# Finer column pieces for the last row tile's accumulate and store, and a reordered far-edge loop on the vector engine

A Trainium2 kernel in raw Bass, reviewed for correctness before it was run.

## The reference

~~~python
import numpy as np
import jax
import jax.numpy as jnp
def _softmax(x, axis=-1):
    return jax.nn.softmax(x, axis=axis)
def _gelu(x):
    return jax.nn.gelu(x, approximate=True)
def _silu(x):
    return jax.nn.silu(x)
def _sigmoid(x):
    return jax.nn.sigmoid(x)
def _layernorm(x, axis=-1, eps=1e-05):
    m = jnp.mean(x, axis=axis, keepdims=True)
    v = jnp.var(x, axis=axis, keepdims=True)
    return (x - m) / jnp.sqrt(v + eps)
def _scatter_add(tgt, idx, src, axis=0):
    return tgt.at[idx].add(src)
def _segment_sum(src, seg, n):
    return jax.ops.segment_sum(src, seg, n)
kernel_name = 'mk_gnn_ffn_d1_gnn_r16_893932'
def setup_inputs(seed: int=0):
    np.random.seed(seed)
    _w = jnp.asarray
    def _rec_inputs():
        import jax
        import jax.numpy as jnp
        _gk = jax.random.key(seed)
        x = -0.0003019 + 1 * jax.random.normal(jax.random.fold_in(_gk, 1), (625, 1024), jnp.float32)
        src = jax.random.randint(jax.random.fold_in(_gk, 2), (20000,), 0, 625, jnp.int32)
        dst = jax.random.randint(jax.random.fold_in(_gk, 3), (20000,), 0, 625, jnp.int32)
        _o = jnp.argsort(dst, stable=True)
        src = src[_o]
        dst = dst[_o]
        edge_type_2 = jax.random.randint(jax.random.fold_in(_gk, 12), (20000,), 0, 2, jnp.int32)
        return (x, src, dst, edge_type_2)
    x, src, dst, edge_type_2 = _rec_inputs()
    def _L0_gnn_setup():
        import jax, jax.numpy as jnp
        import numpy as np
        D_MODEL = 1024
        D_FF = 286
        NUM_REL = 2
        EPS = 1e-06
        def t5_layer_norm(x, weight):
            var = jnp.mean(jnp.square(x.astype(jnp.float32)), axis=-1, keepdims=True)
            return weight * (x * jax.lax.rsqrt(var + EPS))
        def rgcn_conv(x, edge_index, edge_type, W_rel, W_root, bias):
            N = x.shape[0]
            src, dst = (edge_index[0], edge_index[1])
            h_src = x[src]
            out = x @ W_root + bias
            for r in range(NUM_REL):
                w = (edge_type == r).astype(x.dtype)
                msg = h_src @ W_rel[r] * w[:, None]
                sums = jax.ops.segment_sum(msg, dst, num_segments=N)
                cnt = jax.ops.segment_sum(w, dst, num_segments=N)
                out = out + sums / jnp.maximum(cnt, 1.0)[:, None]
            return out
        key = jax.random.key(seed)
        ks = jax.random.split(key, 8)
        N, E = (1250, 20000)
        hidden_states = jax.random.normal(ks[0], (N, D_MODEL), dtype=jnp.float32)
        edge_index = jax.random.randint(ks[1], (2, E), 0, N, dtype=jnp.int64)
        edge_type = jax.random.randint(ks[2], (E,), 0, NUM_REL, dtype=jnp.int64)
        ln_weight = jnp.ones((D_MODEL,), dtype=jnp.float32)
        W_rel = jax.random.normal(ks[3], (NUM_REL, D_MODEL, D_FF), dtype=jnp.float32) * (1.0 / np.sqrt(D_MODEL))
        W_root = jax.random.normal(ks[4], (D_MODEL, D_FF), dtype=jnp.float32) * (1.0 / np.sqrt(D_MODEL))
        conv_bias = jnp.zeros((D_FF,), dtype=jnp.float32)
        wo_weight = jax.random.normal(ks[5], (D_FF, D_MODEL), dtype=jnp.float32) * (1.0 / np.sqrt(D_FF))
        return {'hidden_states': hidden_states, 'edge_index': edge_index, 'edge_type': edge_type, 'ln_weight': ln_weight, 'W_rel': W_rel, 'W_root': W_root, 'conv_bias': conv_bias, 'wo_weight': wo_weight}
    _L0_gnn_all = _L0_gnn_setup()
    _L0_gnn_in = {k: v for k, v in _L0_gnn_all.items() if k in ('ln_weight', 'W_rel', 'W_root', 'conv_bias', 'wo_weight')}
    del _L0_gnn_all
    def _L0_ffn_setup():
        import jax, jax.numpy as jnp
        import numpy as np
        D_MODEL = 1024
        HIDDEN = 256
        NUM_EXPERTS = 8
        TOP_K = 2
        NUM_SHARED = 2
        def _gelu(x):
            return jax.nn.gelu(x, approximate=False)
        key = jax.random.key(seed)
        ks = jax.random.split(key, 12)
        s = 0.02
        return {'x': jax.random.normal(ks[0], (2, 128, D_MODEL), dtype=jnp.float32), 'rW': jax.random.normal(ks[1], (D_MODEL, NUM_EXPERTS), dtype=jnp.float32) * s, 'rb': jnp.zeros((NUM_EXPERTS,), dtype=jnp.float32), 'W1': jax.random.normal(ks[2], (NUM_EXPERTS, D_MODEL, HIDDEN), dtype=jnp.float32) * s, 'b1': jnp.zeros((NUM_EXPERTS, HIDDEN), dtype=jnp.float32), 'W2': jax.random.normal(ks[3], (NUM_EXPERTS, HIDDEN, D_MODEL), dtype=jnp.float32) * s, 'b2': jnp.zeros((NUM_EXPERTS, D_MODEL), dtype=jnp.float32), 'sW1': jax.random.normal(ks[4], (NUM_SHARED, D_MODEL, HIDDEN), dtype=jnp.float32) * s, 'sb1': jnp.zeros((NUM_SHARED, HIDDEN), dtype=jnp.float32), 'sW2': jax.random.normal(ks[5], (NUM_SHARED, HIDDEN, D_MODEL), dtype=jnp.float32) * s, 'sb2': jnp.zeros((NUM_SHARED, D_MODEL), dtype=jnp.float32)}
    _L0_ffn_all = _L0_ffn_setup()
    _L0_ffn_in = {k: v for k, v in _L0_ffn_all.items() if k in ('rW', 'rb', 'W1', 'b1', 'W2', 'b2', 'sW1', 'sb1', 'sW2', 'sb2')}
    del _L0_ffn_all
    return {'x': x, 'src': src, 'dst': dst, 'edge_type_2': edge_type_2, 'L0_gnn_ln_weight': _L0_gnn_in['ln_weight'], 'L0_gnn_W_rel': _L0_gnn_in['W_rel'], 'L0_gnn_W_root': _L0_gnn_in['W_root'], 'L0_gnn_conv_bias': _L0_gnn_in['conv_bias'], 'L0_gnn_wo_weight': _L0_gnn_in['wo_weight'], 'L0_ffn_rW': _L0_ffn_in['rW'], 'L0_ffn_rb': _L0_ffn_in['rb'], 'L0_ffn_W1': _L0_ffn_in['W1'], 'L0_ffn_b1': _L0_ffn_in['b1'], 'L0_ffn_W2': _L0_ffn_in['W2'], 'L0_ffn_b2': _L0_ffn_in['b2'], 'L0_ffn_sW1': _L0_ffn_in['sW1'], 'L0_ffn_sb1': _L0_ffn_in['sb1'], 'L0_ffn_sW2': _L0_ffn_in['sW2'], 'L0_ffn_sb2': _L0_ffn_in['sb2']}
def reference(x, src, dst, edge_type_2, L0_gnn_ln_weight, L0_gnn_W_rel, L0_gnn_W_root, L0_gnn_conv_bias, L0_gnn_wo_weight, L0_ffn_rW, L0_ffn_rb, L0_ffn_W1, L0_ffn_b1, L0_ffn_W2, L0_ffn_b2, L0_ffn_sW1, L0_ffn_sb1, L0_ffn_sW2, L0_ffn_sb2):
    import jax
    import jax.numpy as jnp
    def _L0_gnn_ref(hidden_states, edge_index, edge_type, ln_weight, W_rel, W_root, conv_bias, wo_weight):
        import jax, jax.numpy as jnp
        import numpy as np
        D_MODEL = 1024
        D_FF = 286
        NUM_REL = 2
        EPS = 1e-06
        def t5_layer_norm(x, weight):
            var = jnp.mean(jnp.square(x.astype(jnp.float32)), axis=-1, keepdims=True)
            return weight * (x * jax.lax.rsqrt(var + EPS))
        def rgcn_conv(x, edge_index, edge_type, W_rel, W_root, bias):
            N = x.shape[0]
            src, dst = (edge_index[0], edge_index[1])
            h_src = x[src]
            out = x @ W_root + bias
            for r in range(NUM_REL):
                w = (edge_type == r).astype(x.dtype)
                msg = h_src @ W_rel[r] * w[:, None]
                sums = jax.ops.segment_sum(msg, dst, num_segments=N)
                cnt = jax.ops.segment_sum(w, dst, num_segments=N)
                out = out + sums / jnp.maximum(cnt, 1.0)[:, None]
            return out
        norm_x = t5_layer_norm(hidden_states, ln_weight)
        y = jax.nn.elu(rgcn_conv(norm_x, edge_index, edge_type, W_rel, W_root, conv_bias))
        y = y @ wo_weight
        return hidden_states + y
    def _L0_ffn_ref(x, rW, rb, W1, b1, W2, b2, sW1, sb1, sW2, sb2):
        import jax, jax.numpy as jnp
        import numpy as np
        D_MODEL = 1024
        HIDDEN = 256
        NUM_EXPERTS = 8
        TOP_K = 2
        NUM_SHARED = 2
        def _gelu(x):
            return jax.nn.gelu(x, approximate=False)
        B, L, D = x.shape
        xf = x.reshape(-1, D)
        sh = _gelu(jnp.einsum('td,sdh->sth', xf, sW1) + sb1[:, None, :])
        shared = jnp.einsum('sth,shd->std', sh, sW2) + sb2[:, None, :]
        shared = shared.mean(axis=0)
        gates = xf @ rW + rb
        topk_vals, topk_idx = jax.lax.top_k(gates, TOP_K)
        topk_probs = jax.nn.softmax(topk_vals, axis=-1)
        onehot = topk_idx[:, :, None] == jnp.arange(NUM_EXPERTS)[None, None, :]
        w = jnp.sum(topk_probs[:, :, None] * onehot, axis=1)
        h = _gelu(jnp.einsum('td,edh->eth', xf, W1) + b1[:, None, :])
        y = jnp.einsum('eth,ehd->etd', h, W2) + b2[:, None, :]
        moe = jnp.einsum('te,etd->td', w, y)
        return (shared + moe).reshape(B, L, D)
    edge_index = jnp.stack([src, dst])
    x = x + _L0_gnn_ref(_layernorm(x, axis=-1), edge_index, edge_type_2, L0_gnn_ln_weight, L0_gnn_W_rel, L0_gnn_W_root, L0_gnn_conv_bias, L0_gnn_wo_weight)
    x = x + _L0_ffn_ref(_layernorm(x, axis=-1)[None], L0_ffn_rW, L0_ffn_rb, L0_ffn_W1, L0_ffn_b1, L0_ffn_W2, L0_ffn_b2, L0_ffn_sW1, L0_ffn_sb1, L0_ffn_sW2, L0_ffn_sb2)[0]
    return x
_drawn_inputs = setup_inputs
def setup_inputs(seed=0):
    import zlib
    import numpy as np
    out = dict(_drawn_inputs(seed))
    spreads = {'L0_gnn_ln_weight': (1.0, 0.2),
     'L0_gnn_conv_bias': (0.0, 0.1),
     'L0_ffn_rb': (0.0, 0.428),
     'L0_ffn_b1': (0.0, 0.8),
     'L0_ffn_b2': (0.0, 0.1),
     'L0_ffn_sb1': (0.0, 0.8),
     'L0_ffn_sb2': (0.0, 0.1)}
    factors = {}
    for name, (base, spread) in spreads.items():
        noise = np.random.default_rng([zlib.crc32(name.encode()), seed]).standard_normal(out[name].shape)
        drawn = base * np.exp(spread * noise) if base else spread * noise
        out[name] = jnp.asarray(drawn.astype(out[name].dtype))
    for name, factor in factors.items():
        out[name] = (out[name] * factor).astype(out[name].dtype)
    return out
~~~

## The kernel before

This version passed the check below.

Parts that the change does not touch are left out, as marked.

~~~python
import concourse.bass as bass
from concourse import mybir
from contextlib import ExitStack
F32 = mybir.dt.float32
F32R = mybir.dt.float32r
F16 = mybir.dt.float16
I32 = mybir.dt.int32
U32 = mybir.dt.uint32
ALU = mybir.AluOpType
ACT = mybir.ActivationFunctionType
AX = mybir.AxisListType
class Tally:
    def __init__(self, sem):
        self.sem, self.n, self.off = sem, 0, 0
    def mark(self, ins):
        ins.then_inc(self.sem, 1)
        self.n += 1
        return self.n + self.off
    def now(self):
        return self.n + self.off
def program(nc, x, src, dst, rel, ln_w, w_rel, w_root, conv_b, wo, rw, rb, w1, b1, w2, b2, sw1, sb1, sw2, sb2, out):
    N, D = x.shape
    E = src.shape[0]
    R, _, F = w_rel.shape
    NE, _, HID = w1.shape
    NS = sw1.shape[0]
    NX = NE + NS
    P = 128
    T = -(-N // P)
    rows = [min(P, N - t * P) for t in range(T)]
    KD = D // P
    KH = HID // P
    NP = 628
    NL = NP // 2
    CE = 125
    CG = 4
    EG = CG * CE
    G = E // EG
    assert G * EG == E
    assert G <= P
    WD = 20
    ND = N + WD
    NW = -(-N // WD)
    NM = T * R * WD
    assert NM <= 512 and NW * WD <= ND and P <= 256 and NM < 2048
    KF = F // P
    FT = F - KF * P
    T_GAP = 32
    TAIL = 2 * T_GAP + FT
    assert FT <= T_GAP and TAIL <= P
    DH = D // 2
    TOPK = 2
    NT = (TOPK * N + NE * (P - 1)) // P
    def row_parts(n):
        whole = n // 16 * 16
        return [(0, whole)] + ([(whole, n - whole)] if n > whole else [])
    ctx = ExitStack()
    with ctx:
        def sb(name, shape, dt=F32):
            return ctx.enter_context(nc.sbuf_tensor(name, shape, dt))
        def sem(name):
            return ctx.enter_context(nc.semaphore(name))
# ... lines 63 to 65 left out
        W_REL, W_ROOT, W_O = R * KD * F, KD * F, (2 * KF + 1) * D
        UNIT = KD * HID
        assert UNIT == KH * D
        arena_r = sb("arena_r", [P, 2 * (W_ROOT + W_REL) + (2 * KF + 2) * P], F32R)
        def cut(at, n):
            return arena_r[:, at:at + n]
        rel_at = 2 * W_ROOT
# ... lines 73 to 87 left out
        B_GAP = 32
        KB = 2 * B_GAP + NX
# ... lines 90 to 101 left out
        NCG = 6
        cg = [big[:, i * D:(i + 1) * D] for i in range(NCG)]
        assert 2 * UNIT == 4 * D
        SLOT = KD * F
# ... lines 106 to 110 left out
        NXN = 3
# ... lines 112 to 118 left out
        xrow = nc.dram_tensor("xrow", [N, D], F32).ap()
        yrow = nc.dram_tensor("yrow", [NT * P, D], F32).ap()
        HF = F + 2
# ... lines 122 to 128 left out
        N_SH, N_MH = 8, 5
# ... lines 130 to 149 left out
        EC = CG * G
# ... lines 151 to 160 left out
        NCOL = KD + NS * KH
# ... lines 162 to 227 left out
        ps = [ctx.enter_context(nc.psum_tensor(f"ps{i}", [P, 2, 512], F32)) for i in range(4)]
# ... lines 229 to 314 left out
        s_wt = sem("s_wt")
        s_wts = sem("s_wts")
        f_h = sem("f_h")
        f_g = sem("f_g")
# ... lines 319 to 323 left out
        s_sw2 = sem("s_stwo")
        s_xg = [sem(f"s_xg{i}") for i in range(2)]
        s_yd = [sem(f"s_yrow{i}") for i in range(2)]
        s_cg = [sem(f"s_cg{i}") for i in range(NCG)]
        r_t = sem("r_t")
        r_x = sem("r_x")
        r_u = sem("r_u")
        r_c = sem("r_c")
        r_h = sem("r_h")
        r_g = sem("r_g")
        r_hi = sem("r_hi")
        r_lo = sem("r_lo")
        r_w2hi = sem("r_wtwohi")
        r_w2lo = sem("r_wtwolo")
        r_d = sem("r_d")
        r_y = sem("r_y")
        f_y = sem("f_y")
        f_acc = sem("f_acc")
        s_out = sem("s_out")
        NG, NLN = 5, 3
        SW2_AT = (1, NT - 3)
        NLO = NG - 2
        U_SW1, U_SW2 = NLO, NLO + NS
        block = ctx.enter_context(nc.Block())
        @block.sync
        def _(sp):
            def load_x(t):
                for at, n in row_parts(rows[t]):
                    sp.dma_start(y_acc[at:at + n, t, :], x[t * P + at:t * P + at + n, :]).then_inc(s_x[t], 16)
            def raw_free(n):
                sp.wait_ge(s_wlo[n - 2], KD)
            def load_rel(n):
                sp.dma_start(slot[n].rearrange("p (k f) -> p k f", k=KD),
                             w_rel[n].rearrange("(k p) f -> p k f", p=P)).then_inc(s_raw[n], 16)
            load_x(0)
            load_x(1)
            load_rel(0)
            load_rel(1)
            for t in range(2, T):
                load_x(t)
            sp.dma_start(bias_row[:, :], conv_b.rearrange("(a n) -> a n", a=1).to_broadcast([P, F])).then_inc(s_convb, 16)
            raw_free(2)
            sp.dma_start(slot[0].rearrange("p (k f) -> p k f", k=KD),
                         w_root.rearrange("(k p) f -> p k f", p=P)).then_inc(s_raw[0], 16)
            sp.dma_start(rw_sb[:, :, :], rw.rearrange("(k p) e -> p k e", p=P)).then_inc(s_small, 16)
            sp.dma_start(rb_row[:, :], rb.rearrange("(a n) -> a n", a=1).to_broadcast([P, NE])).then_inc(s_small, 16)
            sp.wait_ge(s_xr, T)
            sp.dma_start(wo_raw, wo[0:KF * P, :].rearrange("(k p) n -> p k n", p=P)).then_inc(s_wo[0], 16)
            sp.wait_ge(s_tz, 1)
            for part in range(3):
                for at, n in row_parts(FT):
                    sp.dma_start(tail_raw[part * T_GAP + at:part * T_GAP + at + n],
                                 wo[KF * P + at:KF * P + at + n, :]).then_inc(s_wo[1], 16)
            sp.wait_ge(s_z, 1)
            for part in range(3):
                sp.dma_start(b2_raw[part * B_GAP:part * B_GAP + NE, :], b2).then_inc(s_b2, 16)
                sp.dma_start(b2_raw[part * B_GAP + NE:part * B_GAP + NX, :], sb2).then_inc(s_b2, 16)
            def keep_x3(t):
                sp.wait_ge(s_x3, t + 1)
                for at, n in row_parts(rows[t]):
                    sp.dma_start(xrow[t * P + at:t * P + at + n, :], x3[t % 2][at:at + n, :]).then_inc(s_x3d[t % 2], 16)
            def load_sw1(e):
                sp.dma_start(slot[1 - e][:, 0:UNIT].rearrange("p (k n) -> p k n", k=KD),
# ... lines 387 to 404 left out
            def load_first_w2(e):
                sp.wait_ge(s_lo, U_SW1 + NS - e)
                sp.dma_start(slot[e][:, 0:UNIT].rearrange("p (k n) -> p k n", k=KH), w2v[e]).then_inc(s_sp[e], 16)
            load_first_w1(0)
            keep_x3(3)
            load_first_w1(1)
            load_first_w2(1)
            keep_x3(4)
            load_sw2(0)
            load_first_w2(0)
            for e in range(2):
                sp.wait_ge(s_sp[e], 32)
            sp.wait_ge(s_tab, 1)
            for i in range(NT):
                e = sp.value_load(tab[0:1, 0, i:i + 1], min_val=0, max_val=NE - 1)
                new = sp.value_load(tab[0:1, 1, i:i + 1], min_val=0, max_val=1)
                ring = sp.value_load(tab[0:1, 2, i:i + 1], min_val=0, max_val=1)
                if i >= 2:
                    sp.wait_ge(r_u, i - 1)
                sp.dma_start(big[:, bass.ds(ring * UNIT, UNIT)].rearrange("p (k n) -> p k n", k=KD),
                             w1v[bass.ds(e, 1)].rearrange("e p k n -> (e p) k n"), cond=new).then_inc(s_w1[i % 2], 16)
                if i >= 2:
                    sp.wait_ge(r_w2lo, i - 1)
                sp.dma_start(raw[:, bass.ds(ring * SLOT, UNIT)].rearrange("p (k n) -> p k n", k=KH),
                             w2v[bass.ds(e, 1)].rearrange("e p k n -> (e p) k n"), cond=new).then_inc(s_w2[i % 2], 16)
                if i == SW2_AT[1] - 1:
                    load_sw2(1)
            for t in range(T):
                sp.wait_ge(f_acc, 4 * t + 4)
                for at, n in row_parts(rows[t]):
                    sp.dma_start(out[t * P + at:t * P + at + n, :], y_acc[at:at + n, t, :]).then_inc(s_out, 16)
            sp.wait_ge(s_out, 16 * sum(len(row_parts(r)) for r in rows))
        N_CONST, NZ = 18, 6
        def kf2(v, n):
            return v.rearrange("p (k n) -> p k n", k=n)
        gnn_units = [(kf2(slot[0], KD), rel_hl[0][:, 0], rel_hl[1][:, 0]),
                     (kf2(slot[1], KD), rel_hl[0][:, 1], rel_hl[1][:, 1]),
                     (kf2(slot[0], KD), root_hl[0], root_hl[1]),
                     (wo_raw, wo_hl[0], wo_hl[1]),
                     (tail_raw[2 * T_GAP:TAIL], wo_tail[2 * T_GAP:TAIL], wo_tail[2 * T_GAP:TAIL])]
        def unit_lo(eng, n):
            raw_v, hi_v, lo_v = gnn_units[n]
            eng.wait_ge(s_hi, n + 1 - NLN)
            eng.tensor_tensor(lo_v, raw_v, hi_v.bitcast(F32), ALU.subtract).then_inc(s_lo, 1)
        def weights_lo(eng, n):
            raw_v, hi_v, lo_v = gnn_units[n]
            for k in range(KD):
                eng.wait_ge(s_whi, n * KD + k + 1)
                ins = eng.scalar_tensor_tensor(lo_v[:, k], raw_v[:, k], col_t[:, k:k + 1], hi_v[:, k].bitcast(F32),
                                               ALU.mult, ALU.subtract)
                if n < 2:
                    ins.then_inc(s_wlo[n], 1)
            if n == 2:
                ins.then_inc(s_lo, 1)
        def far_loops(eng):
            return (eng.value_load(far_n[0:1, 0:1], min_val=1, max_val=NW),
                    eng.value_load(far_n[0:1, 1:2], min_val=1, max_val=G))
        @block.gpsimd
        def _(pool):
# ... lines 464 to 504 left out
            def zero(first, last):
                for i in range(first, last):
                    pool.memset(big[:, i * cols:(i + 1) * cols], 0.0).then_inc(s_az, 1)
            zero(0, NZ // 2)
            pool.wait_ge(s_grp, 1)
# ... lines 510 to 513 left out
            def row_scales(tiles):
# ... lines 515 to 519 left out
                pool.wait_ge(s_p, own.n)
                pool.tensor_scalar(scale[:, tiles], scale[:, tiles], -1.0, None, ALU.mult).then_inc(s_scale, 1)
            row_scales(slice(0, 3))
            zero(NZ // 2, NZ)
# ... lines 524 to 530 left out
            pool.wait_ge(s_p, own.n)
            pool.tensor_scalar(nmr[:, :], nmr[:, :], -1.0, None, ALU.mult).then_inc(s_rows, 1)
            def row_scale(t, n):
                r = rows[t]
# ... lines 535 to 548 left out
            for t in range(T):
                row_scale(t, T + t)
            pool.wait_ge(s_x3d[0], 16 * sum(len(row_parts(rows[t])) for t in range(0, T, 2)))
            pool.wait_ge(s_x3d[1], 16 * sum(len(row_parts(rows[t])) for t in range(1, T, 2)))
            pool.wait_ge(s_idx, 1)
            pool.wait_ge(s_agg, T)
# ... lines 555 to 560 left out
            for i in range(2):
                pool.wait_ge(s_yd[i], 16 * len(range(i, NT, 2)))
            for k in range(2 * T):
                t, j = k // 2, k % 2
                if k >= NCG:
                    pool.wait_ge(f_acc, 2 * (k - NCG) + 1)
                pool.indirect_dma_start(cg[k % NCG], None, yrow, bass.IndirectOffsetOnAxis(at_i[:, j, t:t + 1], 0)) \
                    .then_inc(s_cg[k % NCG], 16)
# ... lines 569 to 572 left out
        ROOT = R
        h_steps = [(t, r, k) for t in range(2, T) for r in range(R) for k in range(KD)] \
            + [(0, ROOT, k) for k in range(KD)]
        LO_AT = {6: 3, 9: 10, 17: 3}
# ... lines 577 to 581 left out
        ACT_HOT = tuple(range(11, G, 2))
# ... lines 583 to 600 left out
        def _(act):
            for to, frm, done in ((dst_i, dst, s_dst), (src_i, src, s_edge), (rel_i, rel, s_edge)):
                act.dma_start(to, frm.rearrange("(p e) -> p e", e=EG)).then_inc(done, 16)
            act.dma_start(col_rows[0:KD, :], ln_w.rearrange("(k p) -> k p", p=P)).then_inc(s_col, 16)
            act.dma_start(col_rows[KD:NCOL, :], sb1.rearrange("e (m p) -> (e m) p", p=P)).then_inc(s_col, 16)
# ... lines 606 to 610 left out
            def unit_hi(n):
# ... lines 612 to 615 left out
                else:
                    raw_v, hi_v = tail_raw, wo_tail[0:TAIL]
                    act.wait_ge(s_wo[1], 16 * 3 * len(row_parts(FT)))
                act.activation(hi_v, raw_v, ACT.Copy).then_inc(s_hi, 1)
            def weights_hi(n, first=0, last=KD):
# ... lines 621 to 630 left out
            def stats_centre(t):
                r, row = rows[t], y_acc[0:rows[t], t, :]
                junk = xn[(t + 1) % NXN][0:r, :]
                act.wait_ge(s_x[t], 16 * len(row_parts(r)))
                act.wait_ge(s_xr, t - 1)
                act.activation(junk, row, ACT.Copy, accum_out=sums[0:r, 0, t:t + 1]).then_inc(s_sum, 1)
# ... lines 637 to 672 left out
            def src_distance(i):
                g = ACT_HOT[i]
                if g >= N_SH:
                    act.wait_ge(s_cnt, g - N_SH + 1)
                for c in range(CG):
                    ins = act.activation(src_hot[g % N_SH][:, c // 2, :, c % 2], iota_s[0:CE, :, 0], ACT.Abs,
                                         bias=neg_lo[:, g, c:c + 1])
                ins.then_inc(s_dist, 1)
            def src_hots(i):
                act.wait_ge(s_dist, i + 1)
                hot = src_hot[ACT_HOT[i] % N_SH]
                act.activation(hot, hot, ACT.Relu, bias=1.0, scale=-1.0).then_inc(s_shot, 1)
            def act_hots(first, last):
                for i in range(first, last):
# ... lines 687 to 694 left out
            act.wait_ge(s_grp, 1)
            act.activation(neg_lo, lo_t, ACT.Copy, scale=-1.0).then_inc(s_neg, 1)
            act.wait_ge(s_neg, 1)
            src_distance(0)
# ... lines 699 to 759 left out
            def hidden(q):
                act.wait_ge(f_h, q + 1)
                if q < 2:
                    act.wait_ge(s_x3d[q], 16 * sum(len(row_parts(rows[t])) for t in range(q, T, 2)))
                    act.wait_ge(s_xr, 2 * T)
                else:
# ... lines 766 to 768 left out
            def hidden_hi(q):
                act.wait_ge(f_m, q + 1)
                act.activation(ht_hl[0][:, q, :], g_sb[q % 2], ACT.Copy).then_inc(f_hi, 1)
            def rows_t_out(i):
                act.wait_ge(r_t, i + 1)
# ... lines 774 to 815 left out
            for i in range(NT):
# ... lines 817 to 826 left out
                if i == 5:
                    act.wait_ge(s_b2, 96)
                    act.activation(b2_hl, b2_raw, ACT.Copy).then_inc(s_b2hi, 1)
        @block.vector
        def _(dve):
# ... lines 832 to 843 left out
            def split_rows_lo(t, n):
                dve.wait_ge(s_xhi, n + 1)
                cols = slice(t * P, t * P + rows[t])
                dve.tensor_tensor(xt[:, 1, :, cols], ps_rows(n)[:, :, 0:rows[t]],
                                  xt[:, 0, :, cols].bitcast(F32), ALU.subtract).then_inc(s_xlo, 1)
            def groups():
                dve.wait_ge(s_kt, 1)
# ... lines 851 to 855 left out
                step(dve.tensor_copy(hi_t, src_p))
                step(dve.tensor_scalar(hi_t, hi_t, 7, None, ALU.arith_shift_right))
                v.mark(dve.scalar_tensor_tensor(lo_t, hi_t, -float(P), src_p, ALU.mult, ALU.add))
                v.mark(dve.scalar_tensor_tensor(hr_t, hi_t, float(R), rel_p, ALU.mult, ALU.add))
                step(dve.tensor_scalar(far_f[:, :], ps[2][0:1, 1, G:G + 2], 1.0, None, ALU.min))
                v.mark(dve.tensor_scalar(far_n[:, 0:1], far_f[:, 0:1], float(NW - 1), 1.0, ALU.mult, ALU.add))
                v.mark(dve.tensor_scalar(far_n[:, 1:2], far_f[:, 1:2], float(G - 1), 1.0, ALU.mult, ALU.add))
                v.mark(dve.tensor_copy(d0_i[:, :], d0_b[0:1, :]))
                step(dve.tensor_tensor(off_t, dst_p, d0_v, ALU.subtract))
                v.mark(dve.tensor_scalar(in_t, off_t, float(WD), None, ALU.is_ge))
                step(dve.scalar_tensor_tensor(hr_t, hr_t, float(WD), off_t, ALU.mult, ALU.add))
                step(dve.scalar_tensor_tensor(far_t, dst_p, 1e3, in_t, ALU.add, ALU.mult))
                v.mark(dve.tensor_scalar(far_t, far_t, -1e3, None, ALU.add))
                step(dve.tensor_scalar(in_t, off_t, float(WD), None, ALU.is_lt))
                step(dve.scalar_tensor_tensor(v_t, hr_t, 1.0, in_t, ALU.add, ALU.mult))
                dve.tensor_tensor(hr_t, hr_t, off_t, ALU.subtract).then_inc(s_grp, 1)
            def stats_x(t):
                stats(t, t, s_x[t], 16 * len(row_parts(rows[t])))
            dve.wait_ge(s_ident, 1)
            stats_x(0)
            stats_x(1)
            dve.wait_ge(s_dst, 16)
            step(dve.tensor_copy(dst_f, dst_i))
            v.mark(dve.tensor_reduce(ends[:, 0:1], dst_f, AX.X, ALU.min))
            step(dve.tensor_reduce(ends[:, 1:2], dst_f, AX.X, ALU.max))
            v.mark(dve.scalar_tensor_tensor(over[:, :], ends[:, 0:1], float(WD), ends[:, 1:2], ALU.add, ALU.is_le))
            dve.tensor_copy(d0_rows[:, :], ends[:, 0:1].to_broadcast([G, P])).then_inc(s_kf, 1)
            split_rows_lo(0, 0)
            dve.wait_ge(s_colt, 1)
            weights_lo(dve, 0)
            split_rows_lo(1, 1)
            groups()
            weights_lo(dve, 1)
            split_rows_lo(2, 2)
            def hots(n, lo, key, both=True):
                def compare(hot, columns, index):
                    shape = [CE, CG // 2, columns.shape[1], 2]
                    return dve.tensor_tensor(
                        hot, columns[0:CE].rearrange("p (q k) c -> p q k c", q=1).to_broadcast(shape),
                        index.rearrange("p (q a c) -> p q a c", a=1, c=2).to_broadcast(shape), ALU.is_equal)
                if both:
                    compare(src_hot[n % N_SH], iota_s, lo)
                return compare(key_hot[n % N_MH], iota_m, key)
            def add_counts(n, at):
                part = a_t[:, :, :, bass.ds(at, WD)]
                return dve.tensor_tensor(part, part, count_bank(n).rearrange("p (s r d) -> p s r d", s=T, r=R), ALU.add)
            def first_dst(g):
                return dve.value_load(d0_i[0:1, g:g + 1], min_val=0, max_val=N - 1)
            def add_group(g, at):
                dve.wait_ge(s_cnt, g + 1)
                if g == 0:
                    dve.wait_ge(s_az, NZ)
                else:
                    dve.wait_ge(s_add, g)
                add_counts(g, at).then_inc(s_add, 1)
            LAG = 3
            assert LAG < N_MH
            dve.wait_ge(s_grp, 1)
            starts = []
            for g in range(G + LAG):
                if g in LO_AT:
                    at = list(LO_AT).index(g)
                    if at == 1:
                        weights_lo(dve, 2)
                    else:
                        split_rows_lo(3 + at // 2, 3 + at // 2)
                if g < G:
                    hots(g, lo_t[:, g, :], v_t[:, g, :], g not in ACT_HOT).then_inc(s_hot, 1)
                    starts.append(first_dst(g))
                if g >= LAG:
                    add_group(g - LAG, starts[g - LAG])
            windows, members = far_loops(dve)
            dve.wait_ge(s_add, G)
            FAR_OPS = 6
            with dve.Fori(0, windows) as w:
                dve.tensor_scalar(w_base[:, :], w_base[:, :], float(WD), None, ALU.add).then_inc(s_fw, 1)
                with dve.Fori(0, members) as g:
                    dve.wait_ge(s_fw, w + 1)
                    done = (w * G + g) * FAR_OPS
                    far, hr = (t[:, bass.ds(g, 1), :].rearrange("p a c -> p (a c)") for t in (far_t, hr_t))
                    dve.tensor_scalar(far_d[:, :], far, w_base[:, :], None, ALU.subtract).then_inc(s_far, 1)
                    dve.wait_ge(s_far, done + 1)
                    dve.tensor_scalar(far_m[:, :], far_d[:, :], 0.0, None, ALU.is_ge).then_inc(s_far, 1)
                    dve.scalar_tensor_tensor(far_u[:, :], far_d[:, :], 1.0, hr, ALU.add, ALU.add).then_inc(s_far, 1)
                    dve.wait_ge(s_far, done + 3)
                    dve.scalar_tensor_tensor(far_m[:, :], far_d[:, :], float(WD), far_m[:, :],
                                             ALU.is_lt, ALU.mult).then_inc(s_far, 1)
                    dve.wait_ge(s_far, done + 4)
                    dve.tensor_tensor(far_v[:, :], far_u[:, :], far_m[:, :], ALU.mult).then_inc(s_far, 1)
                    dve.wait_ge(s_far, done + 5)
                    hots(G, lo_t[:, bass.ds(g, 1), :].rearrange("p a c -> p (a c)"), far_v[:, :]).then_inc(s_fh, 1)
                    dve.wait_ge(s_fc, w * G + g + 1)
                    add_counts(G, w * WD).then_inc(s_far, 1)
            dve.memset(far_u[:, :], 0.0).then_inc(s_at, 1)
            dve.wait_ge(s_rw, 1)
            dve.tensor_tensor(rw_hl[:, :, 1, :], rw_sb[:, :, :], rw_hl[:, :, 0, :].bitcast(F32),
                              ALU.subtract).then_inc(s_rw, 1)
            for n in range(NLN, NG):
                unit_lo(dve, n)
            def split_lo(e, second):
                raw_v, hi_v, lo_v = unit_views(e, second)
                dve.wait_ge(s_hi, (U_SW2 if second else U_SW1) + e + 3 - NLN)
                dve.tensor_tensor(lo_v, raw_v, hi_v.bitcast(F32), ALU.subtract).then_inc(s_lo, 1)
            def elu_lo(t):
                dve.wait_ge(s_yhi, t + 1)
                r, mids = rows[t], slice(T_GAP, T_GAP + FT)
                dve.tensor_tensor(yt_hl[1][:, :, 0:r], yt_bank(t)[:, 0:KF, 0:r],
                                  yt_hl[0][:, :, 0:r].bitcast(F32), ALU.subtract)
                dve.tensor_tensor(yt_tail[mids, 0:r], yt_bank(t)[mids, KF, 0:r],
                                  yt_tail[mids, 0:r].bitcast(F32), ALU.subtract).then_inc(s_ylo, 1)
            def add_output(t):
                r = rows[t]
                dve.wait_ge(s_o, t + 1)
                dve.wait_ge(s_xh, t + 1)
                dve.tensor_tensor(y_acc[0:r, t, :], y_acc[0:r, t, :],
                                  ps[0][0:r, :, :].rearrange("p a n -> p (a n)"), ALU.add).then_inc(s_x2, 1)
            def add_last_output():
                t, r = T - 1, rows[-1]
                dve.wait_ge(s_xh, T)
                for h in range(2):
                    half = y_acc[0:r, t, h * DH:(h + 1) * DH]
                    if h == 0:
                        dve.wait_ge(s_oh, 1)
                        step(dve.tensor_tensor(half, half, ps[0][0:r, h, :], ALU.add))
                    else:
                        dve.wait_ge(s_o, T)
                        dve.tensor_tensor(half, half, ps[0][0:r, h, :], ALU.add).then_inc(s_x2, 1)
# ... lines 983 to 989 left out
            for s in range(T + 2):
# ... lines 991 to 997 left out
                if s < T:
# ... lines 999 to 1008 left out
                    for k in range(R):
# ... lines 1010 to 1013 left out
                        dve.wait_ge(s_v, v.n)
                    dve.tensor_scalar(m_sb[0:r, :], z_sb[0:r, :], 0.0, None, ALU.min).then_inc(s_m, 1)
                    step(dve.tensor_scalar(z_sb[0:r, :], z_sb[0:r, :], 0.0, None, ALU.max))
                    dve.wait_ge(s_e, s + 1)
# ... lines 1018 to 1055 left out
            dve.tensor_tensor(mask[:, :, :], one_hot[:, 0], one_hot[:, 1], ALU.add).then_inc(s_mask, 1)
            dve.tensor_tensor(gd[:, :], top[:, :, 1], top[:, :, 0], ALU.subtract).then_inc(s_gd, 1)
            dve.wait_ge(s_pos, 1)
            counts = ps[1][:, 1, T * NE:(T + 1) * NE]
# ... lines 1060 to 1089 left out
            step(dve.tensor_scalar(til_e[:, :], til_e[:, :], float(NE - 1), None, ALU.min))
            dve.tensor_scalar(til_hot[:, :], til_e[:, :], e_row[:, :], None, ALU.is_equal).then_inc(s_eh, 1)
            v.mark(dve.tensor_copy(tab[:, 0, :], til_e[0:1, :]))
            v.mark(dve.memset(til_new[:, 0:1], 1.0))
# ... lines 1094 to 1107 left out
            def hidden_scale(q):
                dve.wait_ge(f_g, q + 1)
                dve.tensor_scalar(g_sb[q % 2], g_sb[q % 2], 1.0 / NS, None, ALU.mult).then_inc(f_m, 1)
            def hidden_lo(q):
                dve.wait_ge(f_hi, q + 1)
                dve.tensor_tensor(ht_hl[1][:, q, :], g_sb[q % 2], ht_hl[0][:, q, :].bitcast(F32),
                                  ALU.subtract).then_inc(f_lo, 1)
            for q in range(2):
                hidden_scale(q)
# ... lines 1117 to 1132 left out
            dve.tensor_tensor(w_sb[:, :, B_GAP:B_GAP + NX], w_sb[:, :, 0:NX], w_hi[:, :, :].bitcast(F32),
                              ALU.subtract).then_inc(s_w, 1)
            for q in range(2, 4):
                hidden_scale(q)
            def tile_lo(i):
                dve.wait_ge(r_hi, i + 1)
                dve.tensor_tensor(hh[i % 2][1], h_act[i % 2], hh[i % 2][0].bitcast(F32), ALU.subtract).then_inc(r_lo, 1)
            def w2_lo(i, ring):
                dve.wait_ge(r_w2hi, i + 1)
                dve.tensor_tensor(w2_hl[i % 2][1], raw[:, bass.ds(ring * SLOT, UNIT)].rearrange("p (k n) -> p k n", k=KH),
                                  w2_hl[i % 2][0].bitcast(F32), ALU.subtract).then_inc(r_w2lo, 1)
            def keep_y(i):
                dve.wait_ge(r_d, i + 1)
                if i >= 2:
                    dve.wait_ge(s_yd[i % 2], 16 * (i // 2))
                else:
                    dve.wait_ge(f_lo, 4)
                dve.tensor_copy(y_out[i % 2], down_bank(i)[:, :, :].rearrange("p a n -> p (a n)")).then_inc(r_y, 1)
# ... lines 1151 to 1159 left out
            tile_lo(0)
            ring_next = rings[1]
            for i in range(NT):
                ring, ring_next = ring_next, ring_of(i + 2) if i + 2 < NT else None
                if i + 1 < NT:
                    keep_u(i + 1)
                    w2_lo(i + 1, ring)
                    tile_lo(i + 1)
                keep_y(i)
                if i - 1 in SW2_AT:
                    split_lo(SW2_AT.index(i - 1), True)
                if i == 6:
                    dve.wait_ge(s_b2hi, 1)
                    dve.tensor_tensor(b2_hl[2 * B_GAP:KB], b2_raw[2 * B_GAP:KB, :], b2_hl[2 * B_GAP:KB].bitcast(F32),
                                      ALU.subtract).then_inc(s_b2lo, 1)
            dve.wait_ge(s_wt, 1)
            dve.tensor_copy(w_t[:, 0:N], ps[1][0:KB, :, :].rearrange("p a n -> p (a n)")[:, 0:N]).then_inc(s_wts, 1)
            def add_routed(k):
                t, j = k // 2, k % 2
                r = rows[t]
                dve.wait_ge(s_cg[k % NCG], 16 * (k // NCG + 1))
                dve.wait_ge(f_acc, 2 * k)
                dve.scalar_tensor_tensor(y_acc[0:r, t, :], cg[k % NCG][0:r, :], pr[0:r, j, t:t + 1], y_acc[0:r, t, :],
                                         ALU.mult, ALU.add).then_inc(f_acc, 1)
            def add_block(b):
                t, h = block_of(b)
                dve.wait_ge(f_y, b + 1)
                dve.wait_ge(f_acc, 2 * b + 1)
                dve.tensor_tensor(y_acc[0:rows[t], t, h * DH:(h + 1) * DH], y_acc[0:rows[t], t, h * DH:(h + 1) * DH],
                                  ps[2 + b % 4 // 2][0:rows[t], b % 2, :], ALU.add).then_inc(f_acc, 1)
            for b in range(2 * T):
                add_routed(b)
                add_block(b)
        @block.tensor
        def _(pe):
            def hilo(out_ap, parts, start=True, stop=True):
                n = 3 * len(parts)
                k = 0
                for (lh, ll), (rh, rl) in parts:
                    for a, b in ((lh, rh), (lh, rl), (ll, rh)):
                        ins = pe.matmul(out_ap, a, b, start=start and k == 0, stop=stop and k == n - 1)
                        k += 1
                return ins
            def rows_t(source, ready, t, n):
                pe.wait_ge(ready, t + 1)
                if n >= 2:
                    pe.wait_ge(s_xlo, 1 if n == 2 else n)
                for k in range(KD):
                    ins = pe.transpose(ps_rows(n)[:, k, 0:rows[t]], source[t % len(source)][0:rows[t], k * P:(k + 1) * P],
                                       ident[0:rows[t], 0:rows[t]])
                ins.then_inc(s_xr, 1)
            def keep_busy(n):
                for _ in range(n):
                    pe.matmul(ps[3][:, 0, :], idle[:, 0:P], idle, start=True, stop=True)
            pe.wait_ge(s_idle, 1)
            keep_busy(14)
# ... lines 1216 to 1225 left out
            for n, v in enumerate((dst_f, src_f, rel_f)):
                for j in range(CG):
                    c = (CG * n + j) * G
                    pe.transpose(ps[3][0:CE, 1, c:c + G], v[:, j * CE:(j + 1) * CE], ident[0:G, 0:G])
            pe.matmul(ps[2][:, 1, 0:G], d0_rows[:, :], ident[0:G, 0:G], start=True, stop=True)
            pe.matmul(ps[2][0:1, 1, G:G + 2], over[:, :], ones_f[0:G, 0:2], start=True, stop=True).then_inc(s_kt, 1)
            def project(t, r):
                cols = slice(t * P, t * P + rows[t])
# ... lines 1234 to 1287 left out
            def count_far():
                windows, members = far_loops(pe)
                with pe.Fori(0, windows) as w:
                    with pe.Fori(0, members) as g:
                        pe.wait_ge(s_fh, w * G + g + 1)
                        count(G).then_inc(s_fc, 1)
            def root(t, whole=True):
                if t >= 2:
                    pe.wait_ge(s_ylo, t - 1)
                cols = slice(t * P, t * P + rows[t])
                return hilo(agg_views(t)[0], [((xt[:, 0, k, cols], xt[:, 1, k, cols]), (root_hl[0][:, k], root_hl[1][:, k]))
                                       for k in range(KD)], start=whole, stop=whole)
            def aggregate(t, r, tiles, start=True, stop=True, part=slice(0, 2)):
                cols = slice(t * P, t * P + rows[t])
                for at, o in agg_views(t)[1][r][part]:
# ... lines 1303 to 1343 left out
            for s in range(T - 1):
# ... lines 1345 to 1357 left out
                if s >= 2:
                    rows_t(x3, s_x3, s - 2, T + s - 2)
                aggregate(s, 1, slot0 + slot1, part=slice(1 if s == 1 else 0, 2)).then_inc(s_agg, 1)
                if s >= 1:
                    output(s - 1)
# ... lines 1363 to 1368 left out
            ins.then_inc(s_slot1, 1)
            root(T - 1, whole=False).then_inc(s_root, 1)
            aggregate(T - 1, 0, slot0, start=False, stop=False)
            elu_t(T - 2)
# ... lines 1373 to 1472 left out
            tile_rows(1)
            tile_hidden(0)
            pe.wait_ge(f_g, 4)
            for i in range(NT):
                ring, ring_next = ring_next, ring_of(i + 2) if i + 2 < NT else None
                if i + 1 < NT:
                    tile_up(i + 1, ring)
                if i + 2 < NT:
                    tile_rows(i + 2)
                if i + 1 < NT:
                    tile_hidden(i + 1)
                tile_down(i)
            pe.wait_ge(s_w, 1)
            pe.wait_ge(r_g, NT)
            for t in range(T):
                ins = pe.transpose(ps[1][:, :, :].rearrange("p a n -> p (a n)")[0:KB, t * P:t * P + rows[t]],
                                   w_sb[0:rows[t], t, :], ident[0:rows[t], 0:rows[t]])
            ins.then_inc(s_wt, 1)
            pe.wait_ge(s_lo, U_SW2 + NS)
            pe.wait_ge(f_lo, 2 * KH)
            pe.wait_ge(r_x, NT)
            for b in range(2 * T):
                t, h = block_of(b)
                cols = slice(t * P, t * P + rows[t])
                o = ps[2 + b % 4 // 2][0:rows[t], b % 2, :]
                if b >= 4:
                    pe.wait_ge(f_acc, 2 * (b - 4) + 2)
                elif b == 2:
                    pe.wait_ge(r_y, NT)
                hilo(o, [((ht_hl[0][:, KH * e + m, cols], ht_hl[1][:, KH * e + m, cols]),
                          (sw2_hl[e][0][:, m, h * DH:(h + 1) * DH], sw2_hl[e][1][:, m, h * DH:(h + 1) * DH]))
                         for e in range(NS) for m in range(KH)], stop=False)
                if b == 0:
                    pe.wait_ge(s_wts, 1)
                    pe.wait_ge(s_b2lo, 1)
                pe.matmul(o, w_t[:, t * P:t * P + rows[t]], b2_hl[:, h * DH:(h + 1) * DH],
                          start=False, stop=True).then_inc(f_y, 1)
    return nc
INS = ["x", "src", "dst", "edge_type_2", "L0_gnn_ln_weight", "L0_gnn_W_rel", "L0_gnn_W_root", "L0_gnn_conv_bias",
       "L0_gnn_wo_weight", "L0_ffn_rW", "L0_ffn_rb", "L0_ffn_W1", "L0_ffn_b1", "L0_ffn_W2", "L0_ffn_b2",
       "L0_ffn_sW1", "L0_ffn_sb1", "L0_ffn_sW2", "L0_ffn_sb2"]
def kernel(**inputs):
    import numpy as np
    import concourse.bacc as bacc
    from concourse.bass_utils import run_bass_kernel_spmd
    nc = bacc.Bacc("TRN2", target_bir_lowering=False, num_devices=1)
    arrays, args = {}, []
    for name in INS:
        a = np.ascontiguousarray(inputs[name])
        arrays[f"in_{name}"] = a
        args.append(nc.dram_tensor(f"in_{name}", a.shape, mybir.dt.from_np(a.dtype), kind="ExternalInput").ap())
    out = nc.dram_tensor("out", inputs["x"].shape, F32, kind="ExternalOutput").ap()
    program(nc, *args, out)
    return run_bass_kernel_spmd(nc, [arrays], core_ids=[0]).results[0]["out"]
~~~

## The change

The change shortens the kernel's tail. The last row tile takes both routed contributions first. Its second half of shared-expert output is then computed in two 256-column pieces in separate PSUM banks, so each piece can be added and stored as soon as it is ready. The far-edge loop on the vector engine loses a wait: the lower-bound half of the window test becomes one fused instruction, and the source one-hot is built while the key is still being computed. The loop bounds are loaded into registers before the last count additions instead of after them.

~~~diff
--- before.py
+++ after.py
@@ -341,8 +341,9 @@
         f_acc = sem("f_acc")
         s_out = sem("s_out")
         NG, NLN = 5, 3
         SW2_AT = (1, NT - 3)
+        LAST_COLS = (slice(0, DH), slice(DH, DH + DH // 2), slice(DH + DH // 2, D))
         NLO = NG - 2
         U_SW1, U_SW2 = NLO, NLO + NS
         block = ctx.enter_context(nc.Block())
         @block.sync
@@ -428,13 +429,15 @@
                 sp.dma_start(raw[:, bass.ds(ring * SLOT, UNIT)].rearrange("p (k n) -> p k n", k=KH),
                              w2v[bass.ds(e, 1)].rearrange("e p k n -> (e p) k n"), cond=new).then_inc(s_w2[i % 2], 16)
                 if i == SW2_AT[1] - 1:
                     load_sw2(1)
-            for t in range(T):
-                sp.wait_ge(f_acc, 4 * t + 4)
+            pieces = [(t, 4 * t + 4, slice(0, D)) for t in range(T - 1)] \
+                + [(T - 1, 4 * T - 1 + n, cols) for n, cols in enumerate(LAST_COLS)]
+            for t, done, cols in pieces:
+                sp.wait_ge(f_acc, done)
                 for at, n in row_parts(rows[t]):
-                    sp.dma_start(out[t * P + at:t * P + at + n, :], y_acc[at:at + n, t, :]).then_inc(s_out, 16)
-            sp.wait_ge(s_out, 16 * sum(len(row_parts(r)) for r in rows))
+                    sp.dma_start(out[t * P + at:t * P + at + n, cols], y_acc[at:at + n, t, cols]).then_inc(s_out, 16)
+            sp.wait_ge(s_out, 16 * sum(len(row_parts(rows[t])) for t, _, _ in pieces))
         N_CONST, NZ = 18, 6
         def kf2(v, n):
             return v.rearrange("p (k n) -> p k n", k=n)
         gnn_units = [(kf2(slot[0], KD), rel_hl[0][:, 0], rel_hl[1][:, 0]),
@@ -886,14 +889,14 @@
             split_rows_lo(1, 1)
             groups()
             weights_lo(dve, 1)
             split_rows_lo(2, 2)
+            def compare(hot, columns, index):
+                shape = [CE, CG // 2, columns.shape[1], 2]
+                return dve.tensor_tensor(
+                    hot, columns[0:CE].rearrange("p (q k) c -> p q k c", q=1).to_broadcast(shape),
+                    index.rearrange("p (q a c) -> p q a c", a=1, c=2).to_broadcast(shape), ALU.is_equal)
             def hots(n, lo, key, both=True):
-                def compare(hot, columns, index):
-                    shape = [CE, CG // 2, columns.shape[1], 2]
-                    return dve.tensor_tensor(
-                        hot, columns[0:CE].rearrange("p (q k) c -> p q k c", q=1).to_broadcast(shape),
-                        index.rearrange("p (q a c) -> p q a c", a=1, c=2).to_broadcast(shape), ALU.is_equal)
                 if both:
                     compare(src_hot[n % N_SH], iota_s, lo)
                 return compare(key_hot[n % N_MH], iota_m, key)
             def add_counts(n, at):
@@ -912,8 +915,10 @@
             assert LAG < N_MH
             dve.wait_ge(s_grp, 1)
             starts = []
             for g in range(G + LAG):
+                if g == G + 1:
+                    windows, members = far_loops(dve)
                 if g in LO_AT:
                     at = list(LO_AT).index(g)
                     if at == 1:
                         weights_lo(dve, 2)
@@ -923,9 +928,8 @@
                     hots(g, lo_t[:, g, :], v_t[:, g, :], g not in ACT_HOT).then_inc(s_hot, 1)
                     starts.append(first_dst(g))
                 if g >= LAG:
                     add_group(g - LAG, starts[g - LAG])
-            windows, members = far_loops(dve)
             dve.wait_ge(s_add, G)
             FAR_OPS = 6
             with dve.Fori(0, windows) as w:
                 dve.tensor_scalar(w_base[:, :], w_base[:, :], float(WD), None, ALU.add).then_inc(s_fw, 1)
@@ -933,18 +937,18 @@
                     dve.wait_ge(s_fw, w + 1)
                     done = (w * G + g) * FAR_OPS
                     far, hr = (t[:, bass.ds(g, 1), :].rearrange("p a c -> p (a c)") for t in (far_t, hr_t))
                     dve.tensor_scalar(far_d[:, :], far, w_base[:, :], None, ALU.subtract).then_inc(s_far, 1)
-                    dve.wait_ge(s_far, done + 1)
-                    dve.tensor_scalar(far_m[:, :], far_d[:, :], 0.0, None, ALU.is_ge).then_inc(s_far, 1)
-                    dve.scalar_tensor_tensor(far_u[:, :], far_d[:, :], 1.0, hr, ALU.add, ALU.add).then_inc(s_far, 1)
-                    dve.wait_ge(s_far, done + 3)
+                    dve.tensor_scalar(far_m[:, :], far, w_base[:, :], 0.0, ALU.subtract, ALU.is_ge).then_inc(s_far, 1)
+                    dve.wait_ge(s_far, done + 2)
                     dve.scalar_tensor_tensor(far_m[:, :], far_d[:, :], float(WD), far_m[:, :],
                                              ALU.is_lt, ALU.mult).then_inc(s_far, 1)
+                    dve.scalar_tensor_tensor(far_u[:, :], far_d[:, :], 1.0, hr, ALU.add, ALU.add).then_inc(s_far, 1)
                     dve.wait_ge(s_far, done + 4)
                     dve.tensor_tensor(far_v[:, :], far_u[:, :], far_m[:, :], ALU.mult).then_inc(s_far, 1)
+                    compare(src_hot[G % N_SH], iota_s, lo_t[:, bass.ds(g, 1), :].rearrange("p a c -> p (a c)"))
                     dve.wait_ge(s_far, done + 5)
-                    hots(G, lo_t[:, bass.ds(g, 1), :].rearrange("p a c -> p (a c)"), far_v[:, :]).then_inc(s_fh, 1)
+                    compare(key_hot[G % N_MH], iota_m, far_v[:, :]).then_inc(s_fh, 1)
                     dve.wait_ge(s_fc, w * G + g + 1)
                     add_counts(G, w * WD).then_inc(s_far, 1)
             dve.memset(far_u[:, :], 0.0).then_inc(s_at, 1)
             dve.wait_ge(s_rw, 1)
@@ -1177,20 +1181,28 @@
             def add_routed(k):
                 t, j = k // 2, k % 2
                 r = rows[t]
                 dve.wait_ge(s_cg[k % NCG], 16 * (k // NCG + 1))
-                dve.wait_ge(f_acc, 2 * k)
+                dve.wait_ge(f_acc, 2 * k if k < 2 * T - 1 else 2 * k - 1)
                 dve.scalar_tensor_tensor(y_acc[0:r, t, :], cg[k % NCG][0:r, :], pr[0:r, j, t:t + 1], y_acc[0:r, t, :],
                                          ALU.mult, ALU.add).then_inc(f_acc, 1)
             def add_block(b):
                 t, h = block_of(b)
                 dve.wait_ge(f_y, b + 1)
                 dve.wait_ge(f_acc, 2 * b + 1)
                 dve.tensor_tensor(y_acc[0:rows[t], t, h * DH:(h + 1) * DH], y_acc[0:rows[t], t, h * DH:(h + 1) * DH],
                                   ps[2 + b % 4 // 2][0:rows[t], b % 2, :], ALU.add).then_inc(f_acc, 1)
-            for b in range(2 * T):
+            for b in range(2 * T - 2):
                 add_routed(b)
                 add_block(b)
+            add_routed(2 * T - 2)
+            add_routed(2 * T - 1)
+            for n, cols in enumerate(LAST_COLS):
+                dve.wait_ge(f_y, 2 * T - 1 + n)
+                dve.wait_ge(f_acc, 4 * T - 2 + n)
+                bank = ps[2 + n // 2][0:rows[-1], n % 2, 0:cols.stop - cols.start]
+                dve.tensor_tensor(y_acc[0:rows[-1], T - 1, cols], y_acc[0:rows[-1], T - 1, cols], bank,
+                                  ALU.add).then_inc(f_acc, 1)
         @block.tensor
         def _(pe):
             def hilo(out_ap, parts, start=True, stop=True):
                 n = 3 * len(parts)
@@ -1490,24 +1502,30 @@
             ins.then_inc(s_wt, 1)
             pe.wait_ge(s_lo, U_SW2 + NS)
             pe.wait_ge(f_lo, 2 * KH)
             pe.wait_ge(r_x, NT)
+            def shared_down(o, t, cols):
+                tokens = slice(t * P, t * P + rows[t])
+                hilo(o, [((ht_hl[0][:, KH * e + m, tokens], ht_hl[1][:, KH * e + m, tokens]),
+                          (sw2_hl[e][0][:, m, cols], sw2_hl[e][1][:, m, cols]))
+                         for e in range(NS) for m in range(KH)], stop=False)
+                if t == 0 and cols.start == 0:
+                    pe.wait_ge(s_wts, 1)
+                    pe.wait_ge(s_b2lo, 1)
+                pe.matmul(o, w_t[:, tokens], b2_hl[:, cols], start=False, stop=True).then_inc(f_y, 1)
             for b in range(2 * T):
                 t, h = block_of(b)
-                cols = slice(t * P, t * P + rows[t])
                 o = ps[2 + b % 4 // 2][0:rows[t], b % 2, :]
                 if b >= 4:
                     pe.wait_ge(f_acc, 2 * (b - 4) + 2)
                 elif b == 2:
                     pe.wait_ge(r_y, NT)
-                hilo(o, [((ht_hl[0][:, KH * e + m, cols], ht_hl[1][:, KH * e + m, cols]),
-                          (sw2_hl[e][0][:, m, h * DH:(h + 1) * DH], sw2_hl[e][1][:, m, h * DH:(h + 1) * DH]))
-                         for e in range(NS) for m in range(KH)], stop=False)
-                if b == 0:
-                    pe.wait_ge(s_wts, 1)
-                    pe.wait_ge(s_b2lo, 1)
-                pe.matmul(o, w_t[:, t * P:t * P + rows[t]], b2_hl[:, h * DH:(h + 1) * DH],
-                          start=False, stop=True).then_inc(f_y, 1)
+                if b < 2 * T - 1:
+                    shared_down(o, t, slice(h * DH, (h + 1) * DH))
+                else:
+                    shared_down(o[:, 0:DH // 2], t, LAST_COLS[1])
+                    pe.wait_ge(f_acc, 2 * (b - 3) + 2)
+                    shared_down(ps[3][0:rows[t], 0, 0:DH // 2], t, LAST_COLS[2])
     return nc
 INS = ["x", "src", "dst", "edge_type_2", "L0_gnn_ln_weight", "L0_gnn_W_rel", "L0_gnn_W_root", "L0_gnn_conv_bias",
        "L0_gnn_wo_weight", "L0_ffn_rW", "L0_ffn_rb", "L0_ffn_W1", "L0_ffn_b1", "L0_ffn_W2", "L0_ffn_b2",
        "L0_ffn_sW1", "L0_ffn_sb1", "L0_ffn_sW2", "L0_ffn_sb2"]
~~~

## The check

The check is the build for the chip, then a run in the instruction-level simulator with its race detector on. The run must end, and the outputs must be finite and agree with the reference within bounds. The ways it can end:

A. it passes
B. a data race: two accesses to the same memory (SBUF, PSUM or DRAM) that nothing orders, a PSUM bank conflict among them
C. a semaphore race: a wait that different increments can meet, or an increment or clear that is not ordered with a wait and can change what the wait sees
D. deadlock or hang: instructions wait on each other for ever, whether the build finds the cycle, the simulator stops, or the run times out
E. NaN or inf turns up in an output or on the way
F. wrong values: finite, but they differ from the reference by more than the check allows
G. a read of memory that was never written or still holds another tile's data, or an access out of bounds
H. the build refuses the kernel: no space, an operand or instruction that the hardware rules do not allow, or a check of the builder such as low-precision accumulation
I. the chip stops the program with an error

## The review, before the run

Sizes used: N=625, so T=5 and the last tile has 113 rows. D=1024, DH=512, G=40, LAG=3, NCG=6, N_SH=8, N_MH=5.

**`f_acc` counts.** The loop `for b in range(2 * T - 2)` gives 16 increments. `add_routed(8)` makes 17, `add_routed(9)` makes 18, and the three column pieces make 19, 20 and 21.
- `add_routed(8)` waits for 16. `add_routed(9)` takes the `2 * k - 1` branch and waits for 17, so its read of `y_acc` follows the previous write.
- The pieces wait for `4 * T - 2 + n`, that is 18, 19 and 20.
- The sync engine waits for 4, 8, 12 and 16, then `4 * T - 1 + n`, that is 19, 20 and 21. All of these are reached in order, and only the vector engine is seen to increment `f_acc`.
- The gathers wait for at most `2 * (9 - 6) + 1` = 7, in the unchanged part of the sequence. `s_cg[2]` and `s_cg[3]` reach 32 as required.

**`f_y` and PSUM banks.** Blocks 0 to 8 give 9 increments, and the two quarter pieces give 10 and 11. The vector engine waits for 9, 10 and 11.
- Tensor side: b=8 writes `ps[2]` bank 0. b=9 writes `ps[2]` bank 1, columns 0:256, then `ps[3]` bank 0, columns 0:256.
- Vector side: `ps[2 + n // 2][..., n % 2, ...]` gives the same three places.
- Bank reuse: b=8 waits for 10 (block 4 added) and b=9 waits for 12 (block 5 added). The extra `pe.wait_ge(f_acc, 2 * (b - 3) + 2)` is 14, which is block 6, the last user of `ps[3]` bank 0.
- Each piece starts its own accumulation in its own bank. The Trainium skill's PSUM page says a first matmul clears the written bits over the whole bank, so two pieces in one bank would have needed care. Here no two open groups share a bank, and no engine reads a bank that the tensor engine is writing.

**Deadlock at the tail.** The tensor engine's last wait (14) needs only blocks up to 6, which it issued earlier. The vector engine's waits on `f_y` need only earlier tensor work. No cycle exists.

**Stores.** There are four whole tiles with one DMA each, and three pieces with `row_parts(113)` = 2 DMAs each. That is 10 DMAs, and the final wait is 160. While one piece is stored, the vector engine writes other columns of the same rows. The slices 0:512, 512:768 and 768:1024 are disjoint in SBUF and in `out`. A detector that used bounding ranges instead of exact patterns could complain here. Concurrent column slices of `xt`, written by vector and read by tensor, suggest it is exact.

**Far loop.** There are six `s_far` increments per trip: `far_d`, `far_m`, `far_m` again, `far_u`, `far_v` and `add_counts`. This matches `FAR_OPS`.
- The fused `far_m` reads `far` and `w_base`, not `far_d`, so it needs no wait on the first operation.
- `done + 2` covers both inputs of the second `far_m` and also the previous trip's `add_counts`.
- `done + 4` covers `far_m` and `far_u`, and `done + 5` covers `far_v`.
- Reuse of `far_m` and `far_u` follows the previous trip's `done + 5`. Reuse of `far_v`, `src_hot[0]` and `key_hot[0]` follows the wait on `s_fc`, or `s_add >= G` on the first trip.
- The early source compare carries no increment, but the later key compare on the same in-order engine carries `s_fh`. The old `hots` relied on the same order.

**Loop bounds.** `if g == G + 1` means g=41, inside `range(43)`. `far_n` was written in `groups()` before later `step` calls and the wait on `s_grp`. At most a few start registers are live then.

**Operands and numerics.** The fused `tensor_scalar` mixes a per-partition scalar with an immediate, in the argument order used for `far_n`. The values are small integers, so the comparison is exact. Only the order of the last additions changes, which affects rounding alone.

**Least trusted place.** The tail's column-sliced stores running beside vector writes, together with the unseen `block_of`. It must give (4, 0) for b=8, and the old output waits of `4 * t + 4` fit `b // 2`. The usual `b % 2` for the half is assumed.

Chances: A 91%, B 3%, C 1%, D 1%, E 0.5%, F 1.5%, G 0.5%, H 1.2%, I 0.3%.

Forecast: A

## The result

The version passed the check. It also gave the right result on a Trainium2 chip.

## An earlier try

An earlier version of this change failed with a data race:

~~~text
PsumBankConflict: PSUM bank conflict (core 0): DVE READ(ps2) and the earlier PE WRITE(ps2) both use PSUM bank 5, partitions 0-31, and nothing orders them: the earlier instruction is PE instruction #1723 and engine DVE is only synchronized with PE instructions through #1710. Two engines may not access one 2048-byte PSUM bank within the same 32-partition quadrant at the same time, reads included and whether or not their bytes overlap (here partitions 0-112 on PE and 0-112 on DVE): the bank is one single-ported RAM per partition and the hardware does not arbitrate. On trn2 the NEFF runs to completion and NRT reports TRAINIUM_NC_ERROR_TYPE_PSUM_COLLISION (NRT_EXEC_COMPLETED_WITH_ERR, code 1004), a colliding read can return corrupted data and a colliding Activation or DVE write is mostly dropped; measured for every pairing of a PE write, an Activation read or write and a DVE read or write in one block, clean across quadrants and across banks. Order the two with a semaphore wait, or put them on different banks. (neuron-cc's scheduler fences such pairs, in a pass concourse does not run; Tile serializes the accesses to each PSUM bank.)
[cut]
~~~

From that version to this one:

~~~diff
--- before.py
+++ after.py
@@ -1193,20 +1193,20 @@
                                   ps[2 + b % 4 // 2][0:rows[t], b % 2, :], ALU.add).then_inc(f_acc, 1)
             for b in range(2 * T - 2):
                 add_routed(b)
                 add_block(b)
             add_routed(2 * T - 2)
             add_routed(2 * T - 1)
             for n, cols in enumerate(LAST_COLS):
                 dve.wait_ge(f_y, 2 * T - 1 + n)
                 dve.wait_ge(f_acc, 4 * T - 2 + n)
-                bank = ps[2 + (2 * T - 2) % 4 // 2][0:rows[-1], :, :].rearrange("p a n -> p (a n)")
-                dve.tensor_tensor(y_acc[0:rows[-1], T - 1, cols], y_acc[0:rows[-1], T - 1, cols], bank[:, cols],
+                bank = ps[2 + n // 2][0:rows[-1], n % 2, 0:cols.stop - cols.start]
+                dve.tensor_tensor(y_acc[0:rows[-1], T - 1, cols], y_acc[0:rows[-1], T - 1, cols], bank,
                                   ALU.add).then_inc(f_acc, 1)
         @block.tensor
         def _(pe):
             def hilo(out_ap, parts, start=True, stop=True):
                 n = 3 * len(parts)
                 k = 0
                 for (lh, ll), (rh, rl) in parts:
                     for a, b in ((lh, rh), (lh, rl), (ll, rh)):
                         ins = pe.matmul(out_ap, a, b, start=start and k == 0, stop=stop and k == n - 1)
@@ -1516,20 +1516,21 @@
                 t, h = block_of(b)
                 o = ps[2 + b % 4 // 2][0:rows[t], b % 2, :]
                 if b >= 4:
                     pe.wait_ge(f_acc, 2 * (b - 4) + 2)
                 elif b == 2:
                     pe.wait_ge(r_y, NT)
                 if b < 2 * T - 1:
                     shared_down(o, t, slice(h * DH, (h + 1) * DH))
                 else:
-                    for cols in LAST_COLS[1:]:
-                        shared_down(o[:, cols.start - DH:cols.stop - DH], t, cols)
+                    shared_down(o[:, 0:DH // 2], t, LAST_COLS[1])
+                    pe.wait_ge(f_acc, 2 * (b - 3) + 2)
+                    shared_down(ps[3][0:rows[t], 0, 0:DH // 2], t, LAST_COLS[2])
     return nc
 INS = ["x", "src", "dst", "edge_type_2", "L0_gnn_ln_weight", "L0_gnn_W_rel", "L0_gnn_W_root", "L0_gnn_conv_bias",
        "L0_gnn_wo_weight", "L0_ffn_rW", "L0_ffn_rb", "L0_ffn_W1", "L0_ffn_b1", "L0_ffn_W2", "L0_ffn_b2",
        "L0_ffn_sW1", "L0_ffn_sb1", "L0_ffn_sW2", "L0_ffn_sb2"]
 def kernel(**inputs):
     import numpy as np
     import concourse.bacc as bacc
     from concourse.bass_utils import run_bass_kernel_spmd
     nc = bacc.Bacc("TRN2", target_bir_lowering=False, num_devices=1)
~~~

## Which parts matter

Each of these was run through the same check:

- the change without its part at lines 937 to 946 (from `dve.wait_ge(s_far, done + 1)`) of the kernel before: passed the check
- the change without its part at lines 1494 to 1509 (from `for b in range(2 * T):`) of the kernel before: deadlocked ("DeadlockException: Deadlock detected! / simulate(): machine quiescent with 5 timeline(s) still parked — deadlock: /   core 0 I-1020: parked on SemWait { wait: SyncWait { sync_type: semaphore, id: 228, ant_name: Some("f_acc"), wait_mode: sem_ge_imm, wait_value: Some(21), wait_reg: None }, receive_overhead_ns: 0 }")

## Why

With N=625, T=5, DH=512 and D=1024, the last tile's output is added in three column pieces: 0:512, 512:768 and 768:1024.

**PSUM banks.** For b=8 the tensor engine fills `ps[2]` bank 0. For b=9 it fills 256 columns of `ps[2]` bank 1, then `ps[3][0:rows[t], 0, 0:DH // 2]`. The vector engine picks the same three places with `ps[2 + n // 2][0:rows[-1], n % 2, 0:cols.stop - cols.start]`, so each add reads a bank that later matmuls do not touch.

The earlier try shows that, with these waits, this separation is needed. It put both quarter pieces in `ps[2]` bank 1, in disjoint columns. `f_y` reaching 10 released the first quarter's add while the second quarter's matmuls into that bank were still unordered with it.

The race message names bank 5, which fits `ps[2]` bank 1 at two banks per tensor. The gap from PE #1710 to #1723 is 13. One `shared_down` issues 13 matmuls (4 parts times 3, plus the bias one), so this fits one whole piece. The rule is per bank and quadrant, whether or not bytes overlap.

**Reuse of `ps[3]` bank 0.** Block 6 used it last, and its add brings `f_acc` to 14. The wait already made for b=9 is `2 * (b - 4) + 2` = 12, which covers block 5 only. The new `pe.wait_ge(f_acc, 2 * (b - 3) + 2)` is 14 and closes that gap. Without it, nothing would order the new matmuls after the read of block 6 (not run).

**Semaphore counts.** The shortened loop gives 16 increments of `f_acc`. The two routed adds give 17 and 18, and the pieces give 19, 20 and 21.
- `add_routed(9)` waits for `2 * k - 1` = 17. The old `2 * k` = 18 would wait for its own increment (not run).
- `f_y` reaches 11: nine blocks and two quarter pieces.

The run without the tensor-engine part shows how tightly these counts bind. There the old loop raises `f_y` only to 10. In code order, the vector engine stands at `dve.wait_ge(f_y, 2 * T - 1 + n)` with n=2, which asks for 11, before its last add. The sync engine stands at its last `sp.wait_ge(f_acc, done)`, which asks for 21. So the sync engine waits for the vector engine's last add, and the vector engine waits for an eleventh increment that no tensor instruction makes. The message prints the wait for 21; the wait for 11 is counted from the code.

**Stores.** Each piece is stored after its own add, and the slices are disjoint in `y_acc` and `out`. The final wait is 16 × (4 + 3 × 2) = 160. The race detector accepted stores that nothing orders against adds to other columns.

**Far loop.** Six `s_far` increments per trip match `FAR_OPS = 6`. The fused `far_m` reads `far` and `w_base`, so it does not depend on `far_d`. `done + 2` orders both before the second `far_m`. The run without this part also passed, so the rewrite is not needed for correctness.

**Not settled.** `far_loops` loads both bounds with `min_val=1`, and they rise to NW and G only if some group of 500 edges has destinations at least WD=20 apart. With about 32 edges per node that is unlikely for these inputs. An edge that is not far gets `far_t` = -1000, so a single trip would test little of the rewritten arithmetic. No output shows the trip counts; many trips with real far edges are not run. The earlier register load at `g == G + 1` has no run of its own.

## On a chip

The stated result covers a chip run as well as the simulator: the output was right on a Trainium2 chip. That leaves open other timings, inputs that make the far loop run many trips, and whether the tail became faster, since no time is shown; the trip counts rest on the `far_loops` code. The Trainium skill's page "PSUM — Partial Sum Buffer" says the hardware does not arbitrate a bank collision, so safety under other timings rests on the bank split and the waits.

## The review in hindsight

The forecast was right. The deciding step was the bank count: "Vector side: `ps[2 + n // 2][..., n % 2, ...]` gives the same three places", together with the wait of 14 traced to "block 6, the last user of `ps[3]` bank 0". The earlier try failed on the first of these, the bank assignment; no run tests the wait of 14 alone.

One weak point is the reason given first for separate banks. The review says the first matmul "clears the written bits over the whole bank, so two pieces in one bank would have needed care". The quarter pieces run one after the other, and the same skill page says the bits are cleared but not the data, so a finished first piece would have kept its values. What failed in the earlier try was a vector read beside a tensor write in one bank. The review names that danger for the pieces in the closing clause of the same item, "no engine reads a bank that the tensor engine is writing".

The review also gave least trust to the column-sliced stores and `block_of`. The runs point to the PSUM hand-over and the `f_y` and `f_acc` counts as the tight places.

It checked the far loop's waits well, but did not ask how many trips the inputs cause.

## What to carry to other kernels

When one matmul output is split so that a reader can start on the first piece early, give each piece its own PSUM bank: disjoint columns in one bank still conflict, as the earlier try showed. Then look up the last user of every bank newly borrowed and check that the producer waits for that user's count, not just for the count of the old bank. When pieces are added, recount every semaphore on all the engines involved; the run in which the tensor engine kept the old number of increments deadlocked.
